# A change to a kernel

A Trainium2 kernel in Tile. Each change is traced through the code before it is run; then its result is given, and at the end why.

## The inputs

From the reference program:

~~~python
kernel_name = 'mk_decoder_postln_d1_seqx_r2_0d2d95'
~~~

The reference program's inputs, by name, type and shape:

~~~text
x: float32 [8, 512, 512]
ctx_1024: float32 [8, 512, 512]
mask_BxS2_bf1: bool [8, 512]
L0_attn_ln_w: float32 [512]
L0_attn_ln_b: float32 [512]
L0_attn_in_proj_w: float32 [512, 2048]
L0_attn_conv_w: float32 [1024, 4]
L0_attn_conv_b: float32 [1024]
L0_attn_x_proj_w: float32 [1024, 64]
L0_attn_dt_proj_w: float32 [32, 1024]
L0_attn_dt_proj_b: float32 [1024]
L0_attn_A_log: float32 [1024, 16]
L0_attn_D_param: float32 [1024]
L0_attn_out_proj_w: float32 [1024, 512]
L0_attn_res_scale: float32 [1]
L0_xattn_Wq: float32 [512, 512]
L0_xattn_bq: float32 [512]
L0_xattn_Wk: float32 [512, 512]
L0_xattn_bk: float32 [512]
L0_xattn_Wv: float32 [512, 512]
L0_xattn_bv: float32 [512]
L0_xattn_Wo: float32 [512, 512]
L0_xattn_bo: float32 [512]
L0_ffn_wg: float32 [32, 512]
L0_ffn_w1: float32 [32, 512, 512]
L0_ffn_w2: float32 [32, 512, 512]
L0_ffn_w3: float32 [32, 512, 512]
L0_ffn_sw1: float32 [512, 512]
L0_ffn_sw2: float32 [512, 512]
L0_ffn_sw3: float32 [512, 512]
~~~

## The kernel

This version passes the check below. Parts that the changes do not touch are left out, as marked.

~~~python
from contextlib import ExitStack
from itertools import chain
import concourse.bass as bass
import concourse.tile as tile
from concourse import mybir
from concourse.masks import make_identity
F32 = mybir.dt.float32
I32 = mybir.dt.int32
U8 = mybir.dt.uint8
AF = mybir.ActivationFunctionType
ALU = mybir.AluOpType
AX = mybir.AxisListType
PSUM = bass.MemoryType.PSUM
DRAM = bass.MemoryType.DRAM
P = 128
B, S, D = 8, 512, 512
DC = D // P
EPS = 1e-5
LN_EXP = "natural_log_exp_and_others"
DI = 1024
NST = 16
RANK = 32
CC = DI // P
T = 256
NT_ = T // P
NG = NST // 4
NQ = 4
QP = P // NQ
NB = 4
NPB = 3
HS = S // 2
NH = 16
HD = 32
SC = S // P
E = 32
K = 4
G = 8
EG = E // G
LG = 4
N = B * S
CAP = int(1.25 * N * K / E)
SLOTS = E * CAP
CJ = CAP // P
HALF = CAP // 2
COLS = (256, 224, HALF, 288)
ROW = D + E + 1
def layernorm(nc, pool, tiles, outs, name, wait=lambda part: part, then=None):
    n = len(tiles)
    mv = pool.tile([P, n, 2], F32, tag=f"{name}mv")
    for j, t in enumerate(tiles):
        st = pool.tile([P, 6], F32, tag=f"{name}st")
        nc.vector.bn_stats(st, t)
        nc.vector.bn_aggr(mv[:, j, :], st)
    v = pool.tile([P, n], F32, tag=f"{name}v")
    nc.vector.tensor_scalar(v, mv[:, :, 1], EPS, None, ALU.add)
    def roots():
        r = pool.tile([P, n], F32, tag=f"{name}r")
        nc.scalar.activation(r, v, AF.Ln)
        nc.scalar.activation(r, r, AF.Exp, scale=-0.5)
        def scaled():
            m = pool.tile([P, n], F32, tag=f"{name}m")
            nc.vector.tensor_tensor(m, v, r, ALU.mult)
            nc.vector.tensor_tensor(m, m, r, ALU.mult)
            nc.vector.tensor_scalar(m, m, -0.5, 1.5, ALU.mult, ALU.add)
            nc.vector.tensor_tensor(r, r, m, ALU.mult)
            less = pool.tile([P, n], F32, tag=f"{name}less")
            nc.vector.scalar_tensor_tensor(less, mv[:, :, 0], -1.0, r, ALU.mult, ALU.mult)
            for j, (t, o) in enumerate(zip(tiles, outs)):
                nc.scalar.activation(o, t, AF.Identity, bias=less[:, j : j + 1], scale=r[:, j : j + 1])
            if then:
                then()
        return wait(scaled)
    return wait(roots)
def layers(ctx, tc, a, x1d, filld, based, xbuf, arm):
    nc = tc.nc
    mp = ctx.enter_context(tc.tile_pool(name="l_mamba", bufs=1))
    bcp = ctx.enter_context(tc.tile_pool(name="l_bc", bufs=2 * NST // NG))
    cp = ctx.enter_context(tc.tile_pool(name="l_const", bufs=1))
    sm = ctx.enter_context(tc.tile_pool(name="l_small", bufs=2))
    gm = ctx.enter_context(tc.tile_pool(name="l_gate", bufs=1))
    p1 = ctx.enter_context(tc.tile_pool(name="l_p1", bufs=1))
    p2 = ctx.enter_context(tc.tile_pool(name="l_p2", bufs=2))
    p3 = ctx.enter_context(tc.tile_pool(name="l_p3", bufs=2))
    dp = ctx.enter_context(tc.tile_pool(name="l_dram", bufs=2, space=DRAM))
    psm = ctx.enter_context(tc.tile_pool(name="l_psm", bufs=2, space=PSUM))
    psy = ctx.enter_context(tc.tile_pool(name="l_psy", bufs=1, space=PSUM))
    pss = ctx.enter_context(tc.tile_pool(name="l_pss", bufs=2, space=PSUM))
    pso = ctx.enter_context(tc.tile_pool(name="l_pso", bufs=1, space=PSUM))
    ident = cp.tile([P, P], F32, name="l_ident")
    make_identity(nc, ident)
    def const(name, shape, src):
        t = cp.tile(shape, F32, name=f"l_{name}")
        nc.sync.dma_start(t, src)
        return t
    def rows(w):
        return w.rearrange("(c p) f -> p c f", p=P)
    def pieces():
# ... lines 98 to 107 left out
        for n, src in enumerate(order + [None]):
            nxt = None
            if src is not None:
                nxt = mp.tile([P, 4 * 2 * P], F32, tag="wm", name="wm", bufs=3).rearrange(
# ... lines 112 to 117 left out
    def begun(it):
        first = next(it)
        return chain([first], it)
    x0 = mp.tile([P, NT_, D], F32, tag="xt", name="xt")
# ... lines 122 to 128 left out
    w_dt = cp.tile([2 * RANK, DI], F32, name="l_w_dt")
# ... lines 130 to 135 left out
    bq = cp.tile([P, DC], F32, name="l_bq")
    bk = cp.tile([P, DC], F32, name="l_bk")
    bv = cp.tile([P, DC], F32, name="l_bv")
    wg = cp.tile([P, DC, E], F32, name="l_wg")
    aneg = cp.tile([P, CC, NQ, NG], F32, name="l_aneg")
    conv_tail = cp.tile([P, CC, 3], F32, name="l_conv_tail")
    state = cp.tile([P, CC // 2, NG, 2, NB], F32, name="l_state")
    nothing = cp.tile([P, NB, 1], F32, name="l_nothing")
    nc.gpsimd.memset(nothing, 0.0)
    das = [mp.tile([P, NB, T + 1], F32, name=f"l_da{i}") for i in range(2)]
    for da in das:
        nc.gpsimd.memset(da[:, :, 0:1], 0.0)
    ones = cp.tile([P, P], F32, name="l_ones")
    nc.gpsimd.memset(ones, 1.0)
    fold = cp.tile([P, QP], F32, name="l_fold")
# ... lines 151 to 155 left out
    before = cp.tile([P, P], F32, name="l_before")
# ... lines 157 to 159 left out
    lower = cp.tile([P, G, G], F32, name="l_lower")
# ... lines 161 to 169 left out
    masked = cp.tile([P, SC, E + K], F32, name="l_masked")
    nc.gpsimd.memset(masked[:, :, E:], -2.0)
    tops = cp.tile([P, SC, 8], F32, name="l_tops")
    first = cp.tile([P, E], F32, name="l_first")
    nc.gpsimd.iota(first, pattern=[[CAP, E]], base=-SLOTS, channel_multiplier=0, allow_small_or_imprecise_dtypes=True)
    first = first.unsqueeze(1).to_broadcast([P, SC, E])
    taken = cp.tile([P, SC + 1, E], F32, name="l_taken")
    nc.gpsimd.memset(taken, 0.0)
    qas, kas = [], []
    for i in range(NPB):
        qas.append(cp.tile([P, S], F32, name=f"l_qa{i}"))
        kas.append(cp.tile([P, S + HS], F32, name=f"l_ka{i}"))
# ... lines 182 to 184 left out
    va = cp.tile([P, SC, NH // 2, 3 * HD], F32, name="l_va")
    nc.gpsimd.memset(va[:, :, :, HD : 2 * HD], 1.0)
    def big(tag, name):
        return p1.tile([P, SC * (ROW if tag == "s1" else D)], F32, tag=tag, name=name)
    def quad(tag, name):
        return big(tag, name)[:, 0 : DC * S].rearrange("p (c t) -> p c t", c=DC)
# ... lines 191 to 193 left out
    def clear(e):
        nc.sync.dma_start(
            xbuf[e * CAP : (e + 1) * CAP, :].rearrange("(j p) d -> p j d", p=P),
            zero.unsqueeze(1).to_broadcast([P, CJ, ROW]),
        )
# ... lines 199 to 213 left out
    left, clock = [], []
    def wait(part):
        return (clock[0] + 3 if clock else 0), part
    def behind(part):
        return (clock[0] + 3 - (clock[0] + 2) % 3 if clock else 0), part
    def settle(force=False):
        due, later = [], []
        for x in left:
            (due if force or not clock or x[0] <= clock[0] else later).append(x)
        for _, part in due:
            rest = part()
            if rest:
                later.append(rest if isinstance(rest, tuple) else (0, rest))
        left[:] = later
        return due
    def dry(force=True):
        while settle(force):
            pass
    def load_x(b, t, f):
        f["xt"] = xt = mp.tile([P, NT_, D], F32, tag="xt", name="xt")
        nc.sync.dma_start(xt, a["x"][b, t * T : (t + 1) * T, :].rearrange("(j p) d -> p j d", p=P))
    def norm_x(f):
        xt = f["xt"]
        xs = [xt[:, j, :] for j in range(NT_)]
        return layernorm(nc, sm, xs, xs, "ln1", wait)
    def flip_x(q, f):
        if q == 0:
            f["xnT"], f["xs"] = mp.tile([P, DC, T], F32, tag="xnT", name="xnT"), {}
        xn, xnT = f["xt"], f["xnT"]
        ps = psm.tile([P, 2, T], F32, tag="mm", name="ps_t")
# ... lines 244 to 247 left out
        def scaled():
            for i in range(2):
                dc = 2 * q + i
                nc.scalar.activation(
                    xnT[:, dc, :], ps[:, i, :], AF.Identity, bias=lnb[:, dc : dc + 1], scale=lnw[:, dc : dc + 1]
                )
        return scaled
    def project(f, name):
        w = next(piece)
        ps = psm.tile([P, 2, T], F32, tag="mm", name=name)
# ... lines 258 to 267 left out
    def convolve(t, q, f):
        c0 = 2 * q
        ps = project(f, "ps_x")
        def first_tap():
            xp = mp.tile([P, 2, T + 3], F32, tag="xp", name="xp")
# ... lines 273 to 279 left out
            f["xs"][q] = xs = mp.tile([P, 2, T], F32, tag="xs", name="xs", bufs=5)
# ... lines 281 to 285 left out
            def other_taps():
                for i in range(2):
                    acc = xs[:, i, :]
                    for k in range(1, 4):
                        nc.vector.scalar_tensor_tensor(
                            acc, xp[:, i, k : k + T], cw[:, c0 + i, k : k + 1], acc, ALU.mult, ALU.add
                        )
            return wait(other_taps)
        return first_tap
    def gate_x(q, f):
        if q == 0:
            f["zs"] = mp.tile([P, CC, T], F32, tag="zs", name="zs")
        ps = project(f, "ps_z")
        return lambda: nc.scalar.copy(f["zs"][:, 2 * q : 2 * q + 2, :], ps) and None
    def silu(*tiles):
        for v in tiles:
            tc.keep_in_program_order(nc.scalar.activation(v, v, AF.Silu))
        tc.keep_in_program_order(nc.scalar.preload_act_table_set(LN_EXP))
    def x_proj(f):
        psd = psm.tile([P, 2, T], F32, tag="mm", name="ps_d")
        for c in range(CC):
            nc.tensor.matmul(
                psd[0:64, 0, :], w_x[:, c, :], f["xs"][c // 2][:, c % 2, :], start=(c == 0), stop=(c == CC - 1)
            )
        def spill():
            f["xd"] = xd = mp.tile([64, T], F32, tag="xd", name="xd")
            nc.scalar.copy(xd, psd[0:64, 0, :])
            f["scr"] = scr = dp.tile([2 * NST, T], F32, tag="scr", name="scr")
            nc.sync.dma_start(scr, xd[RANK : RANK + 2 * NST, :])
        return spill
    def bcast(f, g):
        got = []
        for r0 in (g, NST + g):
            t = bcp.tile([P, T], F32, tag="bc", name="bc")
            src = f["scr"].rearrange("(n s g) t -> n g s t", n=2, s=NQ)[r0 // NST, r0 % NST]
            nc.sync.dma_start(t, src.unsqueeze(0).to_broadcast([QP, NQ, T]))
            got.append(t.unsqueeze(1).to_broadcast([P, NB, T]))
        f["bc", g] = got
    def repeat(f, q, what, jj):
        f["rep", what, q, jj] = to = mp.tile([P, 2, 2, T], F32, tag="rep", name="rep", bufs=5)
        for j in range(2):
            r0 = (2 * jj + j) * QP
            src = f["ready", q][what][r0 : r0 + QP].rearrange("c i t -> c (i t)")
            nc.sync.dma_start(
                to[:, j].rearrange("p i t -> p (i t)"), src.unsqueeze(1).to_broadcast([QP, NQ, 2 * T])
            )
    def prepare(q, f):
        ps = psm.tile([P, 2, T], F32, tag="mm", name="ps_dt")
# ... lines 334 to 338 left out
        def exponentials():
            u = mp.tile([P, 2, T], F32, tag="u", name="u")
            dt = mp.tile([P, 2, T], F32, tag="dt", name="dt")
# ... lines 342 to 346 left out
            l = mp.tile([P, 2, T + 3], F32, tag="xp", name="l")[:, :, 0:T]
            nc.scalar.activation(l, u, AF.Ln, bias=1.0)
            w = dtx = mp.tile([P, 2, T], F32, tag="dtx", name="dtx")
            nc.scalar.activation(w, u, AF.Identity, bias=1.0)
            def both():
                nc.vector.scalar_tensor_tensor(w, w, -1.0, u, ALU.add, ALU.subtract)
                nc.vector.tensor_tensor(l, l, w, ALU.subtract)
                nc.vector.tensor_tensor(dt, dt, l, ALU.add)
                nc.vector.tensor_tensor(dtx, dt, f["xs"][q], ALU.mult)
                f["ready", q] = dt, dtx
                return wait(timesD)
            def timesD():
                for i in range(2):
                    c = 2 * q + i
                    nc.scalar.activation(
                        f["xs"][q][:, i, :], f["xs"][q][:, i, :], AF.Identity, scale=dpar[:, c : c + 1]
                    )
            return wait(both)
        return exponentials
    def decays(f, q, g, jj, da):
        dt = f["rep", 0, q, jj]
        for n in range(NB):
            j, i = n // 2, n % 2
            nc.scalar.activation(
                da[:, n, 1:], dt[:, j, i, :], AF.Exp, scale=aneg[:, 2 * q + i, 2 * jj + j, g : g + 1]
            )
    def carry(t, q, g, jj):
        last = state[:, q, g, jj].unsqueeze(2)
        h = mp.tile([P, NB, T + 1], F32, tag="h", name="h", bufs=6)
        nc.scalar.copy(h[:, :, 0:1], last if t else nothing)
        return h
    def steps_in(f, q, g, jj, h):
        dtx = f.pop(("rep", 1, q, jj)) if g == NG - 1 else f["rep", 1, q, jj]
        nc.vector.tensor_tensor(
            h[:, :, 1:], dtx.rearrange("p j i t -> p (j i) t"), f["bc", g][0], ALU.mult
        )
    def scan(da, h):
        flat = h.rearrange("p n t -> p (n t)")
        nc.vector.tensor_tensor_scan(flat, da.rearrange("p n t -> p (n t)"), flat, 0.0, ALU.mult, ALU.add)
    def keep(t, q, g, jj, h):
        if t < S // T - 1:
            nc.scalar.copy(state[:, q, g, jj].unsqueeze(2), h[:, :, T : T + 1])
    def collect(f, q, g, jj, h):
# ... lines 390 to 394 left out
        def products():
            if g == 0:
                f["py"] = psy.tile([P, 2, T], F32, tag="py", name="py")
                nc.tensor.matmul(f["py"], ident, xs, start=True, stop=False)
            for j in range(NQ):
                nc.tensor.matmul(
                    f["py"][j * QP : (j + 1) * QP, :, :],
                    fold,
                    hs[j // 2][:, 2 * (j % 2) : 2 * (j % 2) + 2, 0:T],
                    start=False,
                    stop=g == NG - 1,
                )
        return products
    def gated(q, f):
        f["xs"].pop(q)
        pair = f["zs"][:, 2 * q : 2 * q + 2, :]
        nc.vector.tensor_tensor(pair, pair, f["py"], ALU.mult)
    def twice_x(b, t, f):
        f["o"] = o = mp.tile([P, NT_, D], F32, tag="xt", name="o")
        nc.sync.dma_start(o, a["x"][b, t * T : (t + 1) * T, :].rearrange("(j p) d -> p j d", p=P))
        nc.scalar.mul(o, o, 2.0)
    def back(half, b, t, f):
        if half == 0:
            f["po"] = [psm.tile([P, D], F32, tag="mm", name="po") for j in range(NT_)]
# ... lines 419 to 429 left out
        def norm():
            outs = [o[:, j, :] for j in range(NT_)]
            for j in range(NT_):
                nc.vector.scalar_tensor_tensor(outs[j], pos[j], rs, outs[j], ALU.mult, ALU.add)
            r0 = b * S + t * T
            to = x1d[r0 : r0 + T, :].rearrange("(j p) d -> p j d", p=P)
            return layernorm(nc, sm, outs, outs, "ln2", wait, lambda: nc.sync.dma_start(to, o))
        return wait(norm)
    loaded = {}
    def load(name):
        loaded[name] = w = p2.tile([P, DC, D], F32, tag="wa", name="wa")
        nc.sync.dma_start(w, rows(a[name]))
    def new(shape, name):
        return gm.tile([P, SC, *shape], F32, tag=name, name=name)
    def wide(t, shape):
        return t.to_broadcast([P, SC, *shape])
    def pick(b, x2t, x2T, st):
        pl = psm.tile([P, SC, E], F32, tag="mm", name="ps_l")
        for j in range(SC):
            for dc in range(DC):
                nc.tensor.matmul(
                    pl[:, j, :], x2T[:, dc, j * P : (j + 1) * P], wg[:, dc, :], start=(dc == 0), stop=(dc == DC - 1)
                )
        return wait(lambda: choose(b, x2t, pl, st))
    def choose(b, x2t, pl, st):
        m1 = new([1], "g_m1")
# ... lines 456 to 468 left out
        both = p3.tile([P, D], F32, tag="row", name="g_eq").rearrange("p (n j g h) -> p n j g h", n=2, j=SC, g=G)
# ... lines 470 to 480 left out
        nc.vector.tensor_tensor(w4, w4, kept, ALU.add)
        return wait(lambda: best(b, x2t, sc, st)) if b < B - 1 else best(b, x2t, sc, st)
    def best(b, x2t, sc, st):
        for j in range(SC):
# ... lines 485 to 492 left out
        def weights():
            nc.vector.tensor_scalar(ws, ws, 1e-9, None, ALU.add)
            nc.vector.reciprocal(ws, ws)
            nc.vector.memset(masked[:, :, E:], -2.0)
            nc.vector.tensor_tensor(sc, sc, any_, ALU.mult)
            nc.vector.tensor_tensor(x2t[:, :, D : D + E], sc, wide(ws, [E]), ALU.mult)
            nc.gpsimd.iota(
                x2t.bitcast(I32)[:, :, D + E :], pattern=[[P, SC], [0, 1]], base=b * S, channel_multiplier=1
            )
            return wait(lambda: place(any_, st))
        if b < B - 1:
            return wait(weights)
        st["place"] = weights()[1]
    def place(any_, st):
        flat = any_.rearrange("p j e -> p (j e)")
        pbn = psm.tile([P, 2, SC * E], F32, tag="mm", name="ps_b")
        pb, pn = pbn[:, 0, :], pbn[:, 1, :]
        nc.tensor.matmul(pb, before, flat, start=True, stop=True)
        nc.tensor.matmul(pn, ones, flat, start=True, stop=True)
        return wait(lambda: locate(any_, pb, pn, st))
    def locate(any_, pb, pn, st):
        for j in range(SC):
# ... lines 515 to 527 left out
        st["dest"] = dest = gm.tile([P, SC, K], I32, tag="g_dest", name="dest")
        nc.vector.tensor_scalar(dest, tops[:, :, 0:K], -1.0, None, ALU.add)
        if not clock:
            many, more, at = (taken[:, j, :] for j in (SC, 1, 2))
            nc.vector.tensor_scalar(more, many, float(2 * COLS[1]), -1.0, ALU.is_gt, ALU.mult)
            nc.vector.tensor_scalar(at, many, float(2 * COLS[0]), 3.0, ALU.is_gt, ALU.mult)
            nc.vector.tensor_tensor(more, more, at, ALU.add)
            nc.vector.scalar_tensor_tensor(arm, many, float(2 * COLS[3]), more, ALU.is_le, ALU.add)
        if clock:
            for j in range(SC):
                send(j, st)
    def send(j, st):
        for k in range(K):
            put = nc.gpsimd.indirect_dma_start(
                out=xbuf,
                out_offset=bass.IndirectOffsetOnAxis(ap=st["dest"][:, j, k : k + 1], axis=0),
                in_=st["x2t"][:, j, :],
                in_offset=None,
                bounds_check=SLOTS - 1,
                oob_is_err=False,
            )
            tc.declare_no_dep(put.ins, group="slots", reason="other slots")
            tc.add_to_no_dep_group("slots", put.ins)
    kept = {}
    def sources(b):
        st, todo = {}, []
        def begin():
            load("Wv")
            st["cT"] = cT = quad("s2", "cT")
            nc.sync.dma_start(cT, rows(a["ctx"][b]))
            st["mk"] = mk = p1.tile([P, S], U8, tag="mk", name="mk")
            nc.sync.dma_start(mk, a["mask"][b : b + 1, :].to_broadcast([P, S]))
            kept[b] = [dp.tile([S, D], F32, tag="vd", name="vd"), dp.tile([D, S + HS], F32, tag="kd", name="kd")]
        def values(pc):
            if pc == 0:
                load("Wk")
            w, cT = loaded["Wv"], st["cT"]
            ps = dense(lambda dc: cT[:, dc, pc * P : (pc + 1) * P], lambda dc: w[:, dc, :])
            def put():
                v = p3.tile([P, D], F32, tag="row", name="v")
                nc.scalar.copy(v, ps)
                nc.sync.dma_start(kept[b][0][pc * P : (pc + 1) * P, :], v)
            return put
        def keys(oc):
            if oc == 0 and b:
                load("Wq")
            w, cT = loaded["Wk"], st["cT"]
            ps = dense(lambda dc: w[:, dc, oc * P : (oc + 1) * P], lambda dc: cT[:, dc, :])
            def put():
                k = p3.tile([P, D], F32, tag="row", name="k")
                nc.vector.scalar_tensor_tensor(k, ps, bk[:, oc : oc + 1], st["mk"], ALU.add, ALU.mult)
                nc.sync.dma_start(kept[b][1][oc * P : (oc + 1) * P, 0:S], k)
                less = p3.tile([P, D], F32, tag="row", name="less")[:, 0:HS]
                nc.vector.tensor_tensor(less, k[:, 0:HS], k[:, HS:], ALU.subtract)
                nc.sync.dma_start(kept[b][1][oc * P : (oc + 1) * P, S:], less)
            return put
        todo.append((0, begin, False))
        for j in range(SC):
            todo.append((3.4, lambda j=j: values(j), False))
        for j in range(DC):
            todo.append((3.4, lambda j=j: keys(j), False))
        return todo
    def dense(lhs, rhs, row=None):
        ps = psm.tile([P, S], F32, tag="mm", name="ps_p")
        for dc in range(DC):
            nc.tensor.matmul(ps, lhs(dc), rhs(dc), start=(dc == 0), stop=(dc == DC - 1 and row is None))
        if row is not None:
            nc.tensor.matmul(ps, ones[RANK : 2 * RANK, :], row, start=False, stop=True)
        return ps
    def units(b):
        st = {}
        todo = []
        def begin():
            if b == B - 1:
                load("Wq")
            st["x1T"] = quad("s1", "x1T")
            vd, st["kd"] = kept.pop(b)
            for pc in range(SC):
                for j in range(2):
                    nc.sync.dma_start(
                        va[:, pc, :, 2 * j * HD : (2 * j + 1) * HD],
                        vd[pc * P : (pc + 1) * P, :].rearrange("p (i j d) -> p i j d", j=2, d=HD)[:, :, j, :],
                    )
        def fetch(j):
            st["xr", j] = xr = p2.tile([P, D], F32, tag="xr", name="xr")
            nc.sync.dma_start(xr, x1d[b * S + j * P : b * S + (j + 1) * P, :])
        def flip(j):
            xr = st.pop(("xr", j))
            if j + 2 < SC:
                fetch(j + 2)
            ps = psm.tile([P, DC, P], F32, tag="mm", name="ps_tr")
            for dc in range(DC):
                nc.tensor.transpose(ps[:, dc, :], xr[:, dc * P : (dc + 1) * P], ident)
            return lambda: nc.scalar.copy(st["x1T"][:, :, j * P : (j + 1) * P], ps) and None
        def queries(oc):
            if oc == 0:
                load("Wo")
                st["qT"] = quad("s3", "qT")
            w, x1T = loaded["Wq"], st["x1T"]
            ps = dense(lambda dc: w[:, dc, oc * P : (oc + 1) * P], lambda dc: x1T[:, dc, :])
            return lambda: nc.scalar.activation(
                st["qT"][:, oc, :], ps, AF.Identity, bias=bq[:, oc : oc + 1], scale=HD**-0.5
            ) and None
        def spread(i):
            n = (b * NH // 2 + i) % NPB
            st[i] = qa, ka = qas[n], kas[n]
            for j in range(2):
                r0, r1 = (i % 2) * 2 * HD + j * HD, j * 2 * HD
                nc.sync.dma_start(qa[r1 : r1 + HD, :], st["qT"][r0 : r0 + HD, i // 2, :])
                h0 = (2 * i + j) * HD
                nc.sync.dma_start(ka[r1 : r1 + HD, :], st["kd"][h0 : h0 + HD, :])
                nc.sync.dma_start(ka[r1 + HD : r1 + HD + 1, :], filld[b : b + 1, :])
                nc.sync.dma_start(qa[r1 + HD + 1 : r1 + HD + 2, :], ka[r1 + HD + 2 : r1 + HD + 3, 0:S])
        def maximum(i, lt):
            qa, ka = st[i]
            if lt == 0:
                st["mx", i] = p2.tile([P, SC, 2], F32, tag="mx", name="mx")
            ps = pss.tile([P, 2, S], F32, tag="sc", name="ps_s")
            for j in range(2):
                r = slice(j * 2 * HD, (j + 1) * 2 * HD)
                nc.tensor.matmul(ps[:, j, :], qa[r, lt * P : (lt + 1) * P], ka[r, HS:], start=True, stop=True)
            mx = st["mx", i]
            def ramp():
                up = p2.tile([P, 2, S], F32, tag="eT", name="up")[:, :, 0:HS]
                nc.scalar.activation(up, ps[:, :, HS:], AF.Relu)
                def largest():
                    for j in range(2):
                        nc.vector.tensor_tensor_reduce(
                            up[:, j, :], ps[:, j, 0:HS], up[:, j, :], 1.0, -3e38, ALU.add, ALU.max, mx[:, lt, j : j + 1]
                        )
                return 0, largest
            return ramp
        def negate(i):
            mx = st.pop(("mx", i))
            pm = psm.tile([P, S], F32, tag="mm", name="ps_m")
            for lt in range(SC):
                nc.tensor.transpose(pm[0:2, lt * P : (lt + 1) * P], mx[:, lt, :], ident)
            def put():
                nm = p3.tile([P, D], F32, tag="row", name="nm")
                nc.scalar.mul(nm[0:2, :], pm[0:2, :], -1.0)
                for j in range(2):
                    r0 = j * 2 * HD + HD + 1
                    nc.sync.dma_start(st[i][0][r0 : r0 + 1, :], nm[j : j + 1, :])
            return put
        def weigh(i, kc):
            qa, ka = st[i]
            ps = pss.tile([P, 2, S], F32, tag="sc", name="ps_t")
            for j in range(2):
                r = slice(j * 2 * HD, (j + 1) * 2 * HD)
                nc.tensor.matmul(ps[:, j, :], ka[r, kc * P : (kc + 1) * P], qa[r, :], start=True, stop=True)
            def exponentials():
                st["eT", i, kc] = eT = p2.tile([P, 2, S], F32, tag="eT", name="eT")
                nc.scalar.activation(eT, ps, AF.Exp)
            return exponentials
        def gather(i, kc):
            if kc == 0:
                st["po"] = pso.tile([P, S], F32, tag="po", name="po")
                if i == 0:
                    st["attT"] = quad("s2", "attT")
            po, eT = st["po"], st.pop(("eT", i, kc))
            for j in range(2):
                nc.tensor.matmul(
# ... lines 690 to 697 left out
            def split():
                raw = p3.tile([P, D], F32, tag="row", name="raw")
                nc.scalar.copy(raw, po)
                if i % 2 == 0:
                    st["total"] = p1.tile([P, S], F32, tag="total", name="total")
                attT, total, oc = st["attT"], st["total"], i // 2
                for j in range(2):
                    r0, r1 = (0, HD) if j == 0 else (3 * HD, 2 * HD)
                    to = slice((i % 2) * 2 * HD + j * HD, (i % 2) * 2 * HD + (j + 1) * HD)
                    nc.sync.dma_start(attT[to, oc, :], raw[r0 : r0 + HD, :])
                    nc.sync.dma_start(total[to, :], raw[r1 : r1 + HD, :])
            return split
        def divide(oc):
            attT, total = st["attT"], st["total"]
            late = wait if oc < DC - 1 else lambda part: part
            def inverse():
                r = p3.tile([P, D], F32, tag="row", name="r")
                nc.scalar.activation(r, total, AF.Ln)
                nc.scalar.activation(r, r, AF.Exp, scale=-1.0)
                def newton():
                    nc.vector.tensor_tensor(total, total, r, ALU.mult)
                    nc.vector.scalar_tensor_tensor(total, total, -2.0, r, ALU.add, ALU.mult)
                    nc.vector.scalar_tensor_tensor(
                        attT[:, oc, :], attT[:, oc, :], -1.0, total, ALU.mult, ALU.mult
                    )
                return late(newton)
            return late(inverse)
        def output(lt):
            if lt == 0:
                st["x2t"] = big("s1", "x2t").rearrange("p (j r) -> p j r", j=SC)
                st["x2"] = [st["x2t"][:, j, 0:D] for j in range(SC)]
            xr = st.pop(("xr", lt))
            if lt + 1 < SC:
                fetch(lt + 1)
            w, attT = loaded["Wo"], st["attT"]
            pp = dense(lambda dc: attT[:, dc, lt * P : (lt + 1) * P], lambda dc: w[:, dc, :], bo)
            def add_up():
                nc.vector.tensor_tensor(st["x2"][lt], pp, xr, ALU.add)
                if lt == SC - 1:
                    return layernorm(nc, sm, st["x2"], st["x2"], "ln3")
            return add_up
        def flip2(j):
            if j == 0:
                load("sw3")
                st["x2T"] = quad("s3", "x2T")
            ps = psm.tile([P, DC, P], F32, tag="mm", name="ps_tr")
            for dc in range(DC):
                nc.tensor.transpose(ps[:, dc, :], st["x2"][j][:, dc * P : (dc + 1) * P], ident)
            return lambda: nc.scalar.copy(st["x2T"][:, :, j * P : (j + 1) * P], ps) and None
        def hidden(name, ic):
            x2T = st["x2T"]
# ... lines 749 to 752 left out
            w, hT = loaded[name], st["hT"]
            ps = dense(lambda dc: w[:, dc, ic * P : (ic + 1) * P], lambda dc: x2T[:, dc, :])
            def use():
                if name == "sw3":
                    if "silu" in st:
                        return st["silu"][0], use
                    nc.vector.tensor_tensor(hT[:, ic, :], hT[:, ic, :], ps, ALU.mult)
                    return
                nc.scalar.copy(hT[:, ic, :], ps)
                if ic == DC - 1:
                    st["silu"] = behind(lambda: st.pop("silu") and silu(hT))
                    return st["silu"]
            return use
        def shared(j):
            w, hT = loaded["sw2"], st["hT"]
            pz = dense(lambda dc: hT[:, dc, j * P : (j + 1) * P], lambda dc: w[:, dc, :])
            def out():
                z = p3.tile([P, D], F32, tag="row", name="z")
                nc.vector.tensor_tensor(z, pz, st["x2"][j], ALU.add)
                r0 = b * S + j * P
                nc.sync.dma_start(based[r0 : r0 + P, :], z)
            return out
        def add(weight, fn, *args, dry=False):
            todo.append((weight, lambda: fn(*args), dry))
        more = sources(b + 1) if b + 1 < B else []
        todo += more[:-SC]
# ... lines 779 to 781 left out
        for j in range(SC):
            todo += more[j - SC : len(more) + j - SC + 1]
            add(0.5, flip, j)
        for j in range(DC):
# ... lines 786 to 790 left out
        def max_at(m):
            if late:
                add(0.4, negate, late.pop(), dry=True)
            if m < pairs * SC:
                add(0.9, maximum, m // SC, m % SC)
                if m % SC == SC - 1:
                    late.append(m // SC)
        for m in range(ahead):
            max_at(m)
# ... lines 800 to 811 left out
        add(0, fetch, 0)
        for lt in range(SC):
            add(3.4, output, lt, dry=(lt == 0))
        for j in range(SC):
            add(0.5, flip2, j, dry=(j == 0))
        end = b == B - 1
        if end:
            add(1.5, lambda: pick(b, st["x2t"], st["x2T"], st), dry=True)
        sends = [(0, send, j, st) for j in range(SC)]
        for ic in range(DC):
            add(3.4, hidden, "sw1", ic, dry=(ic == 0))
            if ic == 0 and not end:
                add(1.5, lambda: pick(b, st["x2t"], st["x2T"], st))
        for ic in range(DC):
            add(3.4, hidden, "sw3", ic)
            if end and ic == 0:
                add(0.5, lambda: st["place"]())
            if ic == 1 and end:
                for part in sends:
                    add(*part)
# ... lines 832 to 834 left out
    def biases():
        nc.vector.tensor_scalar(bq, bq, HD**-0.5, None, ALU.mult)
        mu8 = p3.tile([P, D], F32, tag="row", name="mu8").bitcast(U8)[0:B, 0:S]
        nc.sync.dma_start(mu8, a["mask"])
        fl = p3.tile([P, D], F32, tag="row", name="fl")
# ... lines 840 to 842 left out
        less = p3.tile([P, D], F32, tag="row", name="less")[0:B, 0:HS]
        nc.vector.tensor_tensor(less, fl[0:B, 0:HS], fl[0:B, HS:], ALU.subtract)
        nc.sync.dma_start(filld[:, S:], less)
        rep = p3.tile([P, D], F32, tag="row", name="rep")
        psb = psm.tile([P, D], F32, tag="mm", name="ps_bo")
# ... lines 848 to 852 left out
        row = p3.tile([P, D], F32, tag="row", name="bo")[0:1, :]
# ... lines 854 to 858 left out
    def do(fn, *args, first=False):
        if first:
            dry(False)
        rest = fn(*args)
        settle()
        if rest:
            left.append(rest if isinstance(rest, tuple) else (0, rest))
    def finish_silu(*tiles):
        if not clock:
            dry()
        silu(*tiles)
    def work(k):
        front = 6.9 if k in (2, 3) else 3.4 if 4 <= k < 8 or k in (12, 14, 17, 20, 23) else 1.0 if k in (11, 25) else 0.0
        return 1.2 + front
# ... lines 873 to 900 left out
        after = chunks[i + 1] if i + 1 < len(chunks) else None
# ... lines 902 to 913 left out
            def part(fn, *args, first=False):
                parts.append((do, fn, *args, first))
# ... lines 916 to 946 left out
            def run(m):
                clock[0] += 1
                settle()
                for x in thirds[m]:
                    if x[0] is do:
                        do(*x[1:-1], first=x[-1])
                    else:
                        x[0](*x[1:])
# ... lines 955 to 1009 left out
def experts(ctx, tc, a, xbuf, based, arm):
    nc = tc.nc
    cp = ctx.enter_context(tc.tile_pool(name="e_const", bufs=1))
    wp = ctx.enter_context(tc.tile_pool(name="e_w", bufs=2))
    p2 = ctx.enter_context(tc.tile_pool(name="e_p2", bufs=2))
    psx = ctx.enter_context(tc.tile_pool(name="e_psx", bufs=3, space=PSUM))
    psy = ctx.enter_context(tc.tile_pool(name="e_psy", bufs=2, space=PSUM))
    pst = ctx.enter_context(tc.tile_pool(name="e_pst", bufs=2, space=PSUM))
    pso = ctx.enter_context(tc.tile_pool(name="e_pso", bufs=1, space=PSUM))
    ident = cp.tile([P, P], F32, name="e_ident")
    make_identity(nc, ident)
    FH = D // 2
    def load(e):
        got = {}
        got["x"] = xe = p2.tile([P, CJ, ROW], F32, tag="xe", name="xe", bufs=3)
        start = nc.sync.dma_start if e else nc.scalar.dma_start
        nc.sync.dma_start(xe, xbuf[e * CAP : (e + 1) * CAP, :].rearrange("(j p) d -> p j d", p=P))
        for n in ("w1", "w3", "w2"):
            got[n] = w = wp.tile([P, DC, D], F32, tag=n, name=n)
            start(w, a[n][e].rearrange("(c p) f -> p c f", p=P))
        return got
    def A(w, i, j):
        return w[:, 2 * j : 2 * j + 2, i * FH : (i + 1) * FH]
    def BW(w, j, k):
        return w[:, 2 * j : 2 * j + 2, k * FH : (k + 1) * FH]
    def B(x, j, k):
        return x[:, 2 * j : 2 * j + 2, k * HALF : (k + 1) * HALF]
    def room_w(got, n):
        s1, s2, s4 = (wp.tile([P, 2, FH], F32, tag=f"{n}s{i}", name="s", bufs=1 if n == "hT" else 2) for i in (1, 2, 4))
        got[n, "s"] = s1, s2, A(got[n], 1, 0), s4
    def sums_w(got, n):
        w = got[n]
        s1, s2, _, s4 = got[n, "s"]
        for o, x, y, op in (
            (s1, A(w, 1, 0), A(w, 1, 1), ALU.add),
            (s2, s1, A(w, 0, 0), ALU.subtract),
            (A(w, 1, 0), A(w, 0, 0), A(w, 1, 0), ALU.subtract),
            (s4, A(w, 0, 1), s2, ALU.subtract),
        ):
            nc.vector.tensor_tensor(o, x, y, op)
            yield
    def sums_w13(got):
        for n in ("w1", "w3"):
            for i, _ in enumerate(sums_w(got, n)):
                if i % 2:
                    yield
    def flip(got, j, copy=nc.vector.tensor_copy):
        ps = pst.tile([P, D], F32, tag="tr", name="ps_t")
        for dc in range(DC):
            nc.tensor.transpose(ps[:, dc * P : (dc + 1) * P], got["x"][:, j, dc * P : (dc + 1) * P], ident)
        to = got["xT"].rearrange("p c (k t) -> p c k t", k=2)[:, :, :, j * P // 2 : (j + 1) * P // 2]
        copy(to, ps.rearrange("p (c t k) -> p c k t", c=DC, k=2))
    def sums_x(got):
        x = got["xT"]
        t1, t2, t4 = (p2.tile([P, 2, HALF], F32, tag=f"t{i}", name="t") for i in (1, 2, 4))
        got["t"] = t1, t2, B(x, 0, 1), t4
        nc.vector.tensor_tensor(t1, B(x, 0, 1), B(x, 0, 0), ALU.subtract)
        nc.vector.tensor_tensor(t2, B(x, 1, 1), t1, ALU.subtract)
        nc.vector.tensor_tensor(B(x, 0, 1), B(x, 1, 1), B(x, 0, 1), ALU.subtract)
        nc.vector.tensor_tensor(t4, B(x, 1, 0), t2, ALU.subtract)
    def room_w2(got):
        got["t2"] = [wp.tile([P, 2, FH], F32, tag=f"w2t{i}", name="t", bufs=1) for i in range(4)]
    def sums_w2(got):
        w = got["w2"]
        t1, t2, t3, t4 = got["t2"]
        for o, x, y in (
            (t1, BW(w, 0, 1), BW(w, 0, 0)),
            (t2, BW(w, 1, 1), t1),
            (t3, BW(w, 1, 1), BW(w, 0, 1)),
            (t4, BW(w, 1, 0), t2),
        ):
            nc.vector.tensor_tensor(o, x, y, ALU.subtract)
            yield
    def product(ps, w, r, x, more=False):
        cols = ps.shape[-1]
        for n in range(2):
            nc.tensor.matmul(
                ps, w[:, n, r * P : (r + 1) * P], x[:, n, 0:cols], start=not more and n == 0, stop=n == 1,
                skip_group_check=more,
            )
    def hidden(got, r, side, cols):
# ... lines 1091 to 1094 left out
        def keep(ps, m, tag):
            v = p2.tile([P, HALF], F32, tag=f"{tag}{m}", name=tag)[:, 0:cols]
            nc.scalar.copy(v, ps)
            return v
        def use(m, i, k, ps, more=None):
            to = hT.rearrange("p c (t k) -> p c t k", k=2)[:, 2 * i + r, 0:cols, k]
            if more is not None:
                v = more if m else to
                nc.vector.tensor_tensor(v, ps, more, ALU.add)
            else:
                v = ps
            if m:
                nc.vector.tensor_tensor(to, to, v, ALU.mult)
            else:
                nc.scalar.activation(to, v, AF.Silu)
        p1, pu, p5 = [], [], []
        xs = [None, None]
        for m, (w, s1, s2, s3, s4) in enumerate(ws):
            xs[m] = psx.tile([P, HALF], F32, tag="h", name="ps_h")[:, 0:cols]
            product(xs[m], A(w, 0, 0), r, B(x, 0, 0))
            p1.append(keep(xs[m], m, "p1"))
        for m, (w, s1, s2, s3, s4) in enumerate(ws):
            ps = psy.tile([P, HALF], F32, tag="h2", name="ps_h")[:, 0:cols]
            product(ps, A(w, 0, 1), r, B(x, 1, 0))
            use(m, 0, 0, ps, p1[m])
        next(side, None)
        for m, (w, s1, s2, s3, s4) in enumerate(ws):
            product(xs[m], s2, r, t2, more=True)
            pu.append(keep(xs[m], m, "pu"))
        next(side, None)
        ys = []
        for m, (w, s1, s2, s3, s4) in enumerate(ws):
            ys.append(psy.tile([P, HALF], F32, tag="h2", name="ps_h")[:, 0:cols])
            product(ys[m], s1, r, t1)
            p5.append(keep(ys[m], m, "p5"))
        next(side, None)
        for m, (w, s1, s2, s3, s4) in enumerate(ws):
            product(xs[m], s3, r, t3, more=True)
            use(m, 1, 1, xs[m], p5[m])
        for m, (w, s1, s2, s3, s4) in enumerate(ws):
            product(ys[m], s4, r, B(x, 1, 1), more=True)
            use(m, 0, 1, ys[m], pu[m])
        next(side, None)
        for m, (w, s1, s2, s3, s4) in enumerate(ws):
            product(xs[m], A(w, 1, 1), r, t4, more=True)
            use(m, 1, 0, xs[m])
    def fifth(e, got, cols):
        j, y = CJ - 1, got["y"][CJ - 1]
        if 2 * cols <= j * P:
            nc.vector.memset(y, 0.0)
            return
        po = pso.tile([P, D], F32, tag="po", name="po")
        for ic in range(DC):
            nc.tensor.matmul(
                po, got["hT"][:, ic, j * P : (j + 1) * P], got["w2"][:, ic, :], start=(ic == 0), stop=(ic == DC - 1)
            )
        nc.scalar.activation(y, po, AF.Identity, scale=got["x"][:, j, D + e : D + e + 1])
    def give(e, got, side, first):
        xe, hT, w2 = got["x"], got["hT"], got["w2"]
# ... lines 1154 to 1156 left out
        def weight(j):
            return xe[:, j, D + e : D + e + 1]
        def keep(ps, r, tag, j):
            v = p2.tile([P, HALF], F32, tag=f"{tag}{r}", name=tag)[:, 0:FH]
            nc.scalar.activation(v, ps, AF.Identity, scale=weight(j))
            return v
        def use(j, k, ps, more):
            nc.vector.scalar_tensor_tensor(ys[j][:, k * FH : (k + 1) * FH], ps, weight(j), more, ALU.mult, ALU.add)
        def put(j):
            put = nc.gpsimd.indirect_dma_start(
                out=based,
                out_offset=bass.IndirectOffsetOnAxis(ap=xe.bitcast(I32)[:, j, D + E :], axis=0),
                in_=ys[j],
                in_offset=None,
                bounds_check=N - 1,
                oob_is_err=False,
                compute_op=ALU.add,
            )
            tc.declare_no_dep(put.ins, group=f"rows{e}", reason="an expert's slots hold distinct tokens")
            tc.add_to_no_dep_group(f"rows{e}", put.ins)
        s1, s2, s3, s4 = got["hT", "s"]
        next(side, None)
        xs, p1, pu, p5 = [], [], [], []
        for r in both:
            xs.append(psx.tile([P, HALF], F32, tag="h", name="ps_o")[:, 0:FH])
            product(xs[r], A(hT, 0, 0), r, BW(w2, 0, 0))
            p1.append(keep(xs[r], r, "p1", r))
        put(CJ - 1)
        next(side, None)
        for r in both:
            ps = psy.tile([P, HALF], F32, tag="h2", name="ps_o")[:, 0:FH]
# ... lines 1188 to 1193 left out
        for r in both:
            product(xs[r], s2, r, t2, more=True)
            with ExitStack() as late:
                if mybir.EngineType.Activation in first:
                    late.enter_context(tc.issue_after(first[mybir.EngineType.Activation]))
                pu.append(keep(xs[r], r, "pu", r))
        next(side, None)
        zs = []
        for r in both:
            zs.append(psy.tile([P, HALF], F32, tag="h2", name="ps_o")[:, 0:FH])
            product(zs[r], s1, r, t1)
            p5.append(keep(zs[r], r, "p5", 2 + r))
        for r in both:
            product(xs[r], s3, r, t3, more=True)
# ... lines 1208 to 1214 left out
        for r in both:
            product(xs[r], A(hT, 1, 1), r, t4, more=True)
            nc.scalar.activation(ys[2 + r][:, 0:FH], xs[r], AF.Identity, scale=weight(2 + r))
            put(2 + r)
    def between(nxt):
        for j in range(2, CJ):
            flip(nxt, j)
            if j == CJ - 1:
                sums_x(nxt)
            yield
    nxt = load(0)
    nxt["xT"] = p2.tile([P, DC, CAP], F32, tag="xT", name="xT")
# ... lines 1227 to 1247 left out
    def chosen(which, sizes, body):
        if len(sizes) == 1:
            body(sizes[0])
            return
        with tc.If(which < len(sizes) - 1) as few:
            chosen(which, sizes[:-1], body)
        with few.Else():
            body(sizes[-1])
    first = {}
    def choice(e):
        ins, (val,) = nc.values_load_multi_w_load_instructions(arm[0:1, e : e + 1])
        first.update((i.ins.engine, i.ins) for i in ins)
        return val
    which = choice(0)
    for e in range(E):
        got, nxt = nxt, load(e + 1) if e + 1 < E else None
        got["hT"] = p2.tile([P, DC, CAP], F32, tag="hT", name="hT", bufs=1)
        room_w2(got)
        room_w(got, "hT")
        got["y"] = [p2.tile([P, D], F32, tag="y", name="y", bufs=CJ + 2) for j in range(CJ)]
        if nxt:
            nxt["xT"] = p2.tile([P, DC, CAP], F32, tag="xT", name="xT")
            room_w(nxt, "w1")
            room_w(nxt, "w3")
        chosen(which, COLS, lambda cols: first_half(e, got, nxt, cols))
        if nxt:
            which = choice(e + 1)
        give(e, got, between(nxt) if nxt else iter(()), first if nxt else {})
def finish(ctx, tc, based, out):
    nc = tc.nc
    sm = ctx.enter_context(tc.tile_pool(name="c_small", bufs=4))
    pp = ctx.enter_context(tc.tile_pool(name="c_p", bufs=4))
    tc.keep_in_program_order(nc.scalar.preload_act_table_set(LN_EXP))
    last = None
    def sums(i):
        rows = slice(i * S, (i + 1) * S)
        acc = pp.tile([P, SC, D], F32, tag="acc", name="acc")
        nc.sync.dma_start(acc, based[rows, :].rearrange("(p j) d -> p j d", j=SC))
        mv = sm.tile([P, SC, 2], F32, tag="mv", name="mv")
        for j in range(SC):
            st = sm.tile([P, 6], F32, tag="st", name="st")
            nc.vector.bn_stats(st, acc[:, j, :])
            nc.vector.bn_aggr(mv[:, j, :], st)
        v = sm.tile([P, SC], F32, tag="v", name="v")
        nc.vector.tensor_scalar(v, mv[:, :, 1], EPS, None, ALU.add)
        r = sm.tile([P, SC], F32, tag="r", name="r")
        nc.scalar.activation(r, v, AF.Ln)
        nc.scalar.activation(r, r, AF.Exp, scale=-0.5)
        return rows, acc, mv, v, r
    def end(rows, acc, mv, v, r):
        m = sm.tile([P, SC], F32, tag="m", name="m")
        nc.vector.tensor_tensor(m, v, r, ALU.mult)
        nc.vector.tensor_tensor(m, m, r, ALU.mult)
        nc.vector.tensor_scalar(m, m, -0.5, 1.5, ALU.mult, ALU.add)
        nc.vector.tensor_tensor(r, r, m, ALU.mult)
        nc.vector.scalar_tensor_tensor(m, mv[:, :, 0], -1.0, r, ALU.mult, ALU.mult)
        o = pp.tile([P, SC, D], F32, tag="o", name="o")
        for j in range(SC):
            nc.scalar.activation(o[:, j, :], acc[:, j, :], AF.Identity, bias=m[:, j : j + 1], scale=r[:, j : j + 1])
        nc.scalar.dma_start(out[rows, :].rearrange("(p j) d -> p j d", j=SC), o)
    for i in range(B):
        now = sums(i)
        if last:
            end(*last)
        last = now
    end(*last)
def program(tc, a, out):
    nc = tc.nc
    with tc.tile_pool(name="dram", bufs=1, space=DRAM) as dram, tc.tile_pool(name="one", bufs=1) as one:
        x1d = dram.tile([N, D], F32, name="x1d")
        filld = dram.tile([B, S + HS], F32, name="filld")
        based = dram.tile([N, D], F32, name="based")
        xbuf = dram.tile([SLOTS, ROW], F32, name="xbuf")
        arm = one.tile([P, E], I32, name="arm")
        nc.scalar.preload_act_table_set(LN_EXP)
        with ExitStack() as ctx:
            layers(ctx, tc, a, x1d, filld, based, xbuf, arm)
        with ExitStack() as ctx:
            experts(ctx, tc, a, xbuf, based, arm)
        with ExitStack() as ctx:
            finish(ctx, tc, based, out)
def kernel(**inputs):
    import numpy as np
# ... lines 1331 to 1333 left out
    def cols(v):
        return v.reshape(-1, P).T
    layouts = {
        "ctx": lambda v: v.transpose(0, 2, 1),
        "mask": lambda v: v.view(np.uint8),
        "ln_w": cols, "ln_b": cols, "conv_b": cols, "dt_proj_b": cols, "D_param": cols, "bq": cols, "bk": cols,
        "Wq": lambda v: v.T, "Wk": lambda v: v.T, "Wv": lambda v: v.T, "Wo": lambda v: v.T, "wg": lambda v: v.T,
    }
    nc = bacc.Bacc("TRN2", target_bir_lowering=False, num_devices=1)
    arrays, args = {}, {}
    for name, v in inputs.items():
        short = names.get(name) or name.split("_", 2)[2]
        v = np.ascontiguousarray(layouts.get(short, lambda v: v)(np.asarray(v)))
        arrays[f"in_{short}"] = v
        args[short] = nc.dram_tensor(f"in_{short}", v.shape, mybir.dt.from_np(v.dtype), kind="ExternalInput").ap()
    out = nc.dram_tensor("out", (N, D), F32, kind="ExternalOutput").ap()
# ... lines 1350 to 1354 left out
~~~

## The check

Each version is built for the chip and then run in the instruction-level simulator with its race detector on. The run must end, and the outputs must be finite and agree with the reference within bounds. A version can fail by a data race, a semaphore race, a deadlock, NaN or inf, wrong values, a read of memory that it has not written, or a refusal by the build. The simulator fills memory that was never written with NaN and refuses most reads of bytes that still belong to an earlier tile. Tile gives a tile its slot at its first write; tiles of one tag take their slots in the order in which the code first writes them, while other ready work may be reordered; a deadlock over slots is found when the kernel is built.

## Change 1, to the kernel above

~~~diff
--- before.py
+++ after.py
@@ -655,10 +655,15 @@
                         nc.vector.tensor_tensor_reduce(
                             up[:, j, :], ps[:, j, 0:HS], up[:, j, :], 1.0, -3e38, ALU.add, ALU.max, mx[:, lt, j : j + 1]
                         )
-                return 0, largest
+                owed = st.setdefault(("owed", i), [])
+                owed.append(largest)
+                return (clock[0] + 1 if clock else 0), lambda: owed and owed.pop(0)()
             return ramp
         def negate(i):
             mx = st.pop(("mx", i))
+            owed = st.pop(("owed", i))
+            while owed:
+                owed.pop(0)()
             pm = psm.tile([P, S], F32, tag="mm", name="ps_m")
             for lt in range(SC):
                 nc.tensor.transpose(pm[0:2, lt * P : (lt + 1) * P], mx[:, lt, :], ident)
@@ -1278,35 +1283,41 @@
     sm = ctx.enter_context(tc.tile_pool(name="c_small", bufs=4))
     pp = ctx.enter_context(tc.tile_pool(name="c_p", bufs=4))
     tc.keep_in_program_order(nc.scalar.preload_act_table_set(LN_EXP))
-    last = None
-    def sums(i):
-        rows = slice(i * S, (i + 1) * S)
-        acc = pp.tile([P, SC, D], F32, tag="acc", name="acc")
-        nc.sync.dma_start(acc, based[rows, :].rearrange("(p j) d -> p j d", j=SC))
-        mv = sm.tile([P, SC, 2], F32, tag="mv", name="mv")
-        for j in range(SC):
+    accs = []
+    for i in range(B):
+        acc = pp.tile([P, SC, D], F32, tag="acc", name="acc", bufs=B)
+        nc.sync.dma_start(acc, based[i * S : (i + 1) * S, :].rearrange("(p j) d -> p j d", j=SC))
+        accs.append(acc)
+    groups = [(0,), (1, 2), (3, 4), (5, 6), (7,)]
+    def sums(group):
+        n = SC * len(group)
+        mv = sm.tile([P, n, 2], F32, tag="mv", name="mv")
+        for k in range(n):
             st = sm.tile([P, 6], F32, tag="st", name="st")
-            nc.vector.bn_stats(st, acc[:, j, :])
-            nc.vector.bn_aggr(mv[:, j, :], st)
-        v = sm.tile([P, SC], F32, tag="v", name="v")
+            nc.vector.bn_stats(st, accs[group[k // SC]][:, k % SC, :])
+            nc.vector.bn_aggr(mv[:, k, :], st)
+        v = sm.tile([P, n], F32, tag="v", name="v")
         nc.vector.tensor_scalar(v, mv[:, :, 1], EPS, None, ALU.add)
-        r = sm.tile([P, SC], F32, tag="r", name="r")
+        r = sm.tile([P, n], F32, tag="r", name="r")
         nc.scalar.activation(r, v, AF.Ln)
         nc.scalar.activation(r, r, AF.Exp, scale=-0.5)
-        return rows, acc, mv, v, r
-    def end(rows, acc, mv, v, r):
-        m = sm.tile([P, SC], F32, tag="m", name="m")
+        return group, mv, v, r
+    def end(group, mv, v, r):
+        n = SC * len(group)
+        m = sm.tile([P, n], F32, tag="m", name="m")
         nc.vector.tensor_tensor(m, v, r, ALU.mult)
         nc.vector.tensor_tensor(m, m, r, ALU.mult)
         nc.vector.tensor_scalar(m, m, -0.5, 1.5, ALU.mult, ALU.add)
         nc.vector.tensor_tensor(r, r, m, ALU.mult)
         nc.vector.scalar_tensor_tensor(m, mv[:, :, 0], -1.0, r, ALU.mult, ALU.mult)
-        o = pp.tile([P, SC, D], F32, tag="o", name="o")
-        for j in range(SC):
-            nc.scalar.activation(o[:, j, :], acc[:, j, :], AF.Identity, bias=m[:, j : j + 1], scale=r[:, j : j + 1])
-        nc.scalar.dma_start(out[rows, :].rearrange("(p j) d -> p j d", j=SC), o)
-    for i in range(B):
-        now = sums(i)
+        for i, c in enumerate(group):
+            for j in range(SC):
+                t, k = accs[c][:, j, :], i * SC + j
+                nc.scalar.activation(t, t, AF.Identity, bias=m[:, k : k + 1], scale=r[:, k : k + 1])
+            nc.scalar.dma_start(out[c * S : (c + 1) * S, :].rearrange("(p j) d -> p j d", j=SC), accs[c])
+    last = None
+    for group in groups:
+        now = sums(group)
         if last:
             end(*last)
         last = now
~~~

### Trace

**Step 1. The hunks in order.**
- `maximum`: `ramp` no longer returns `0, largest`. It appends `largest` to a list `st["owed", i]` and returns a part due at `clock[0] + 1`. This touches PSUM tag "sc" (pool `l_pss`, 2 slots), SBUF tag "eT" (`l_p2`, 2 slots, name `up`) and tag "mx" (2 slots).
- `negate`: pops `("owed", i)` and calls what remains before its transposes of `mx`.
- `finish`: eight `acc` tiles with `bufs=B` are loaded at the start, and tag "o" disappears. The tags "mv", "v", "r" and "m" hold 4 or 8 columns according to `groups`. The normalisation is written in place into `accs[c]`, which is then stored.

**Step 2. Does every `largest` get issued, once, before the transposes?** Take pair i = 0. `maximum(0, 0)` creates `mx` and issues two matmuls, and `do` appends `(0, ramp)`. A later `settle` finds 0 <= clock and runs `ramp`, which issues the Relu, makes the list and appends largest₀. The returned tuple is truthy, so `settle` keeps it with time clock+1. Trips lt = 1, 2 and 3 reuse the same list through `setdefault`.

Each deferred lambda pops the oldest entry. If the lambda of lt 0 fires in the next tick, it issues largest₀, whose return value is None, so nothing is kept.

**Step 3. Could `negate(i)` run before the last `ramp` has appended?** `max_at` puts `negate` before the next `maximum`, with `dry=True`. The printed `do` has `if first: dry(False)`. The assembly of `thirds` is partly left out; that the flag reaches `first` is indicated by `part(fn, *args, first=False)` and `do(*x[1:-1], first=x[-1])`.

`dry(False)` repeats `settle(False)` until nothing is due. A pending `(0, ramp)` of lt = 3 is due at time 0, so it runs. Its successor at clock+1 is not due and the loop ends. At that point four `ramp`s have run, and the list holds whichever `largest` calls have not fired. `while owed: owed.pop(0)()` issues exactly those, so all of `mx[:, 0..3, :]` is written ahead of `nc.tensor.transpose(pm[0:2, ...], mx[:, lt, :], ident)`. The key exists because `ramp` made it.

**Step 4. What do the stale lambdas do afterwards?** They captured the same list object, now empty. `owed and owed.pop(0)()` yields `[]`, which `settle` treats as no rest. No second reduction is issued. With an empty `clock`, the delay is 0 and the behaviour is the former one. Pair i+1 and the next batch have other keys or another `st`, so an old lambda cannot pop a newer pair's entry.

**Step 5. Late readers of "sc": does a slot deadlock appear?** Suppose one tick holds `maximum` n, n+1 and n+2. The matmul of n+2 needs the slot of `ps` n, whose release depends on ramp n and largest n. Largest n may now stand later in the code than that matmul.

Largest n needs only its matmuls, its Relu and the slot of `mx`. None of these needs tile n+2. The matmul waits on TensorE while the ready Vector instruction can be scheduled.

The same holds in "eT". `up` n+2, or an exponential's `eT`, waits for largest n, which reads an `up` that already owns its slot. The release edges are set by the accessors of each tile, and these accessors are unchanged. The set of slot edges is therefore the former one; only the code position of `largest` moves.

**Step 6. Does the order of first writes in a tag change?** `ramp` still makes and writes `up` at its own point, so the "eT" order stays. `ps` is written in `maximum`, as before. Only `mx` is first written by `largest`, at lt = 0. Since `negate(i)` drains pair i before `maximum(i+1, 0)` is traced, the order is mx 0, 1, 2 and so on. Tile mx i+2 waits for the transposes of `negate(i)`, which come earlier. `silu` pins activations with `keep_in_program_order`; a Relu before it may wait for a `largest` coded after it, but that one is a Vector instruction whose inputs do not include the Silu. How far the pin reaches is not printed.

**Step 7. Races on PSUM by the later read?** `largest` reads `ps[:, j, 0:HS]` with `up` as its other input, so it has one PSUM tensor and one SBUF tensor. The Trainium skill's page on PSUM allows VectorE at most one tensor input from PSUM, and this keeps to it. Relu and reduction touch the same banks from two engines. The reduction also reads what the Relu wrote, so the semaphore for `up` orders them.

**Step 8. `finish`: loads and space.** An `acc` takes 4·512·4 = 8192 bytes per partition, and 8 slots make 65536. Before, 4 "acc" plus 4 "o" made 65536 too. The small tags grow by at most 32 bytes a slot for "mv" and 16 each for "v", "r" and "m", times 4 slots. That growth is small.

Mixed shapes under one tag are sized to the largest. Eight tiles in eight slots never recycle. The loads still come after all `put` calls of `experts` in the code and read `based`, the same tensor that the accumulating DMAs write. The no-dependency groups name only those writes among themselves.

**Step 9. Indices.** For group (0,), n = 4 and k = 0..3 reads `accs[0][:, k, :]`. For group (3, 4), n = 8; k = 5 reads `accs[group[1]][:, 1, :]`, that is batch 4, row 1. In `end`, i = 1, j = 1 gives k = 5, `c` = 4: the same column. Group (7,) is the last. The retained `end(*last)` after the loop handles it; earlier ends cover (0,), (1,2), (3,4) and (5,6). All of 0..7 are stored once, with "(p j) d" on both sides.

**Step 10. In-place output.** `nc.scalar.activation(t, t, AF.Identity, ...)` writes bytes that `bn_stats` read. Its scale r depends on the statistics through mv, v, Ln and Exp, and the tile history also tracks the write after read. The element is read and written at the same address. The store reads `accs[c]` after four tracked activations, and no later load reuses that slot.

**Step 11. Small tags across two groups in flight.** "mv", "v" and "r" have 4 slots with at most two live. "st" turns over per chunk: `bn_aggr` follows `bn_stats` at once. "m" is made and used within `end`. In the column of r, Ln, Exp and the Newton step cover all n columns, so no column is read unwritten.

**Step 12. Weighing.** No fault was followed to a failure. The riskiest access is the delayed `largest` against the transposes of `mx` and against the reuse of "sc". It is closed by `while owed: owed.pop(0)()` before the transposes and by unchanged slot dependencies. What remains is the unprinted scheduling in `thirds`. The forecast is a pass.

Verdict before the run: it passes the check (chance of passing: 86 in 100).

### Result

The version passed the check. It also gave the right result on a Trainium2 chip.

## Why change 1 passed

A near version produced NaN or inf:

~~~text
NonfiniteError: ps_m_2776 has 256 nan elements, 25%
~~~

From that version to this one:

~~~diff
--- before.py
+++ after.py
@@ -656,8 +656,13 @@
                             up[:, j, :], ps[:, j, 0:HS], up[:, j, :], 1.0, -3e38, ALU.add, ALU.max, mx[:, lt, j : j + 1]
                         )
-                return (clock[0] + 1 if clock and lt < SC - 1 else 0), largest
+                owed = st.setdefault(("owed", i), [])
+                owed.append(largest)
+                return (clock[0] + 1 if clock else 0), lambda: owed and owed.pop(0)()
             return ramp
         def negate(i):
             mx = st.pop(("mx", i))
+            owed = st.pop(("owed", i))
+            while owed:
+                owed.pop(0)()
             pm = psm.tile([P, S], F32, tag="mm", name="ps_m")
             for lt in range(SC):
~~~

The tightest place is `negate(i)`, which transposes all four columns of `mx` while the reductions that write them are now deferred.

In the near version `largest` for `lt < SC - 1` was due at `clock[0] + 1`, and only the last was due at 0. The `dry(False)` that the printed `do` runs for a step marked `first` makes only parts already due run. A `ramp` run in the same tick thus left its `largest` pending, and `nc.tensor.transpose(pm[0:2, ...], mx[:, lt, :], ident)` was issued first.

The message fits. `ps_m` is written on 2 rows by 512 columns, 1024 elements; one unwritten `lt` spoils 2 × 128 = 256, which is 25%. Likely `lt` 2; the message does not name it.

In the passing version every `ramp` is due at 0 and appends its `largest` to `st["owed", i]`. Then `while owed: owed.pop(0)()` issues whatever remains before the transposes, whatever the clock says. The late lambda finds an empty list and does nothing. The deciding rule, from the code, is that `settle(False)` skips parts whose time lies ahead. The starting kernel was protected by `return 0, largest`.

In `finish`, all eight `acc` tiles own a slot, so the in-place writes meet no reuse.

The trace in hindsight. The forecast was right. Steps 2 to 4 decided it: the ramps are drained, the list holds exactly the reductions not yet issued, and stale lambdas find it empty. The near run confirms that `dry(False)` leaves parts of `clock[0] + 1` pending. Recounted: 65536 bytes on both sides in `finish`, growth of at most 32 and 16 bytes a slot, k = 5 giving `accs[4]` in group (3, 4). Step 3 partly rested on left-out assembly of `thirds` for the `dry` flag; steps 5 and 6 left the slot order and the reach of the pin to the scheduler. The clean build and run settle both doubts for this version.

To carry over. When a deferred part that writes a tile is given a later due time, check that the consumer's flush reaches parts not yet due, or issues them itself; count the missing share in the message against the tile's pieces.
